# A change to a kernel

A Trainium2 kernel in Tile. Each change is traced through the code before it is run; then its result is given, and at the end why.

## The inputs

From the reference program:

~~~python
kernel_name = 'mk_xattn_ffn_d2_seqx_r8_22d154'
~~~

The reference program's inputs, by name, type and shape:

~~~text
x: float32 [32, 56, 256]
ctx_2048: float32 [32, 1500, 256]
mask_BxS2_bk0: bool [32, 1500]
L0_xattn_decay: float32 []
L0_xattn_W_in: float32 [256, 256]
L0_xattn_b_in: float32 [256]
L0_xattn_W_out: float32 [256, 256]
L0_xattn_b_out: float32 [256]
L0_xattn_gamma: float32 [256]
L0_xattn_beta: float32 [256]
L0_ffn_gate_w: float32 [16, 256]
L0_ffn_w_gate: float32 [16, 176, 256]
L0_ffn_w_up: float32 [16, 176, 256]
L0_ffn_w_down: float32 [16, 256, 176]
L1_ffn_gate_w: float32 [2, 256]
L1_ffn_w_gate: float32 [2, 1024, 256]
L1_ffn_w_up: float32 [2, 1024, 256]
L1_ffn_w_down: float32 [2, 256, 1024]
~~~

## The kernel

This version passes the check below.

~~~python
from contextlib import ExitStack
import concourse.bass as bass
import concourse.tile as tile
from concourse import mybir
from concourse.masks import make_identity
from concourse._compat import with_exitstack
F32 = mybir.dt.float32
U8 = mybir.dt.uint8
AF = mybir.ActivationFunctionType
ALU = mybir.AluOpType
AX = mybir.AxisListType
PSUM = bass.MemoryType.PSUM
DRAM = bass.MemoryType.DRAM
P = 128
B, S, D, T = 32, 56, 256, 1500
KD = D // P
NP = B // 2
GP = 4
NG = NP // GP
TOK = 2 * S
GT = GP * TOK
TA = 11
TM = P * TA
TR = T - TM
NCH = TA + 1
E0, F0, K0 = 16, 176, 6
NF0 = E0 * F0 // P
E1, F1 = 2, 1024
NF1 = E1 * F1 // P
EPS = 1e-5
BIG = 1e30
ISC = 1.0 / 16.0
@with_exitstack
def xattn_ffn_kernel(
    ctx: ExitStack,
    tc: tile.TileContext,
    x: bass.AP,
    cx: bass.AP,
    mask: bass.AP,
    decay: bass.AP,
    w_in: bass.AP,
    b_in: bass.AP,
    w_out: bass.AP,
    b_out: bass.AP,
    gamma: bass.AP,
    beta: bass.AP,
    gw0: bass.AP,
    wg0: bass.AP,
    wu0: bass.AP,
    wd0: bass.AP,
    gw1: bass.AP,
    wg1: bass.AP,
    wu1: bass.AP,
    wd1: bass.AP,
    out: bass.AP,
):
    nc = tc.nc
    V, A, PE, G = nc.vector, nc.scalar, nc.tensor, nc.gpsimd
    const = ctx.enter_context(tc.tile_pool(name="const", bufs=1))
    small = ctx.enter_context(tc.tile_pool(name="small", bufs=3))
    rows = ctx.enter_context(tc.tile_pool(name="rows", bufs=2))
    cpool = ctx.enter_context(tc.tile_pool(name="ctx", bufs=4))
    dram = ctx.enter_context(tc.tile_pool(name="scratch", bufs=1, space=DRAM))
    ident = const.tile([P, P], F32, name="ident")
    make_identity(nc, ident)
    flip = const.tile([P, P], F32, name="flip")
    G.memset(flip, 0.0)
    G.affine_select(
        out=flip, in_=flip, compare_op=ALU.not_equal, fill=1.0,
        base=-(P - 1), pattern=[[1, P]], channel_multiplier=1,
    )
    ones = const.tile([P, P], F32, name="ones")
    G.memset(ones, 1.0)
    eps = const.tile([P, 1], F32, name="eps")
    G.memset(eps, EPS)
    xr = const.tile([P, NP, D], F32, name="xr")
    G.memset(xr, 0.0)
    gw0_sb = const.tile([P, KD, E0], F32, name="gw0_sb")
    gw1_sb = const.tile([P, KD, E1], F32, name="gw1_sb")
    xnp = const.tile([P, KD, NP * P], F32, name="xnp")
    def load_ctx(b):
        c = cpool.tile([P, NCH, D], F32, tag="ctx", name=f"ctx{b}")
        nc.sync.dma_start(
            out=c[:, 0:TA, :], in_=cx[b, 0:TM, :].rearrange("(p j) d -> p j d", j=TA)
        )
        nc.sync.dma_start(out=c[0:TR, TA, :], in_=cx[b, TM:T, :])
        return c
    def chunk(j):
        return P if j < TA else TR
    def norm_scales(src, n):
        st = small.tile([P, GP, 6], F32, tag="st", name="st")
        mv = small.tile([P, GP, 2], F32, tag="mv", name="mv")
        rs = small.tile([P, GP], F32, tag="rs", name="rs")
        for q in range(n):
            V.bn_stats(out=st[:, q, :], in_=src[:, q, :])
            V.bn_aggr(out=mv[:, q, :], in_=st[:, q, :])
        A.activation(rs[:, :n], mv[:, :n, 1], AF.Sqrt, bias=eps)
        V.reciprocal(rs[:, :n], rs[:, :n])
        return mv, rs
    def norm(dst, src, n):
        mv, rs = norm_scales(src, n)
        for q in range(n):
            V.tensor_scalar(
                dst[:, q, :], src[:, q, :], mv[:, q, 0:1], rs[:, q : q + 1],
                ALU.subtract, ALU.mult,
            )
    with tc.tile_pool(name="w0", bufs=1) as w0p:
        wg0_sb = w0p.tile([P, KD, E0 * F0], F32, name="wg0_sb")
        wu0_sb = w0p.tile([P, KD, E0 * F0], F32, name="wu0_sb")
        wd0_sb = w0p.tile([P, NF0, D], F32, name="wd0_sb")
        with tc.tile_pool(name="p1", bufs=1) as p1, tc.tile_pool(
            name="p1_ps", bufs=2, space=PSUM
        ) as ps, tc.tile_pool(name="p1_acc", bufs=1, space=PSUM) as psa:
            kd = p1.tile([1, 4], F32, name="kd")
            nc.sync.dma_start(out=kd[:, 0:1], in_=decay)
            V.scalar_tensor_tensor(
                kd[:, 1:2], kd[:, 0:1], -1.0, kd[:, 0:1], ALU.mult, ALU.min
            )
            A.activation(kd[:, 1:2], kd[:, 1:2], AF.Exp)
            V.tensor_scalar(kd[:, 2:3], kd[:, 1:2], 1.0, None, ALU.add)
            V.reciprocal(kd[:, 2:3], kd[:, 2:3])
            V.tensor_scalar(kd[:, 3:4], kd[:, 0:1], 0.0, kd[:, 1:2], ALU.is_ge, ALU.max)
            V.tensor_tensor(kd[:, 3:4], kd[:, 3:4], kd[:, 2:3], ALU.mult)
            crow = p1.tile([1, T], F32, name="crow")
            V.tensor_tensor_scan(
                crow, kd[:, 3:4].to_broadcast([1, T]), ones[0:1, 0:1].to_broadcast([1, T]), 0.0,
                ALU.mult, ALU.add,
            )
            ccol = p1.tile([P, NCH], F32, name="ccol")
            xv = x.rearrange("(p h) s d -> h s p d", h=2)
            for h in range(2):
                nc.scalar.dma_start(out=xr[64 * h : 64 * h + S, :, :], in_=xv[h])
            nc.scalar.dma_start(out=gw0_sb, in_=gw0)
            nc.scalar.dma_start(out=gw1_sb, in_=gw1)
            win_sb = p1.tile([P, KD, D], F32, name="win_sb")
            wout_sb = p1.tile([P, KD, D], F32, name="wout_sb")
            bin_sb = p1.tile([P, KD], F32, name="bin_sb")
            bout_sb = p1.tile([1, D], F32, name="bout_sb")
            gam = p1.tile([P, D], F32, name="gam")
            bet = p1.tile([P, D], F32, name="bet")
            nc.scalar.dma_start(out=win_sb, in_=w_in)
            nc.scalar.dma_start(out=wout_sb, in_=w_out)
            nc.scalar.dma_start(out=bin_sb, in_=b_in)
            nc.scalar.dma_start(out=bout_sb, in_=b_out)
            nc.scalar.dma_start(out=gam, in_=gamma.partition_broadcast(P))
            nc.scalar.dma_start(out=bet, in_=beta.partition_broadcast(P))
            cz = p1.tile([P, NCH, 2 * B - 1], F32, name="cz")
            G.memset(cz, 0.0)
            cr = ps.tile([P, 512], F32, tag="ps", name="cr")
            crv = crow[:, TR:T].rearrange("o (p j) -> o j p", j=TA)
            for j in range(TA):
                PE.matmul(
                    cr[:, j : j + 1], lhsT=crv[:, j, :], rhs=ones[0:1, 0:1], start=True, stop=True
                )
            PE.matmul(
                cr[0:TR, TA : TA + 1], lhsT=crow[:, 0:TR], rhs=ones[0:1, 0:1],
                start=True, stop=True,
            )
            V.tensor_copy(ccol[:, 0:TA], cr[:, 0:TA])
            V.tensor_copy(ccol[0:TR, TA : TA + 1], cr[0:TR, TA : TA + 1])
            cf = ps.tile([P, 512], F32, tag="ps", name="cf")
            PE.matmul(cf[:, 0:TA], lhsT=flip, rhs=ccol[:, 0:TA], start=True, stop=True)
            for j in range(TA):
                V.tensor_copy(cz[:, j, B - 1 : B], cf[:, TA - 1 - j : TA - j])
            cg = ps.tile([P, 512], F32, tag="ps", name="cg")
            PE.matmul(
                cg[0:TR, 0:1], lhsT=flip[0:TR, P - TR : P], rhs=ccol[0:TR, TA : TA + 1],
                start=True, stop=True,
            )
            V.tensor_copy(cz[0:TR, TA, B - 1 : B], cg[0:TR, 0:1])
            acc = psa.tile([P, D], F32, name="acc")
            ncq = NCH // 4
            w0_after = {12: (wg0_sb, wg0), 18: (wu0_sb, wu0), 24: (wd0_sb, wd0)}
            for b in range(B):
                c = load_ctx(b)
                if b in w0_after:
                    sb, w = w0_after[b]
                    nc.sync.dma_start(out=sb, in_=w)
                for m in range(ncq):
                    for g in range(4):
                        j = 4 * m + g
                        r = chunk(j)
                        PE.matmul(
                            acc[32 * g : 32 * g + 32, :],
                            lhsT=cz[0:r, j, B - 1 - b : 2 * B - 1 - b],
                            rhs=c[0:r, j, :],
                            start=(b == 0 and m == 0),
                            stop=(b == B - 1 and m == ncq - 1),
                        )
            xn0 = p1.tile([P, NP, D], F32, name="xn0")
            for g in range(NG):
                gs = slice(GP * g, GP * g + GP)
                norm(xn0[:, gs, :], xr[:, gs, :], GP)
                for p in range(GP * g, GP * g + GP):
                    G.tensor_tensor(xr[:, p, :], xr[:, p, :], bet, ALU.add)
            sel4 = p1.tile([P, B], F32, name="sel4")
            V.tensor_reduce(sel4, ident.rearrange("p (g b) -> p b g", b=B), AX.X, ALU.add)
            selb = p1.tile([B, B, 64], F32, name="selb")
            V.tensor_copy(selb, ident[0:B, 0:B].unsqueeze(2).to_broadcast([B, B, 64]))
            selbf = selb.rearrange("q b s -> q (b s)")
            cs = p1.tile([P, 1], F32, name="cs")
            V.tensor_reduce(cs, cz[:, :, B - 1], AX.X, ALU.add)
            cp = ps.tile([P, 512], F32, tag="ps", name="cp")
            PE.matmul(cp[:, 0:1], lhsT=ones, rhs=cs, start=True, stop=True)
            call = p1.tile([P, 1], F32, name="call")
            V.tensor_copy(call, cp[:, 0:1])
            bcol = p1.tile([P, KD], F32, name="bcol")
            V.tensor_scalar(bcol, bin_sb, call, 1.0 / T, ALU.mult, ALU.mult)
            acc_sb = p1.tile([P, D], F32, name="acc_sb")
            V.tensor_copy(acc_sb, acc)
            sp = ps.tile([P, 512], F32, tag="ps", name="sp")
            for k in range(KD):
                PE.matmul(
                    sp[:, k * B : (k + 1) * B], lhsT=acc_sb[:, k * P : (k + 1) * P], rhs=sel4,
                    start=True, stop=True,
                )
            s_sb = p1.tile([P, KD, B], F32, name="s_sb")
            V.tensor_copy(s_sb.rearrange("p k b -> p (k b)"), sp[:, 0 : KD * B])
            hp = ps.tile([P, 512], F32, tag="ps", name="hp")
            h_sb = p1.tile([P, KD, B], F32, name="h_sb")
            for e in range(KD):
                for k in range(KD):
                    PE.matmul(
                        hp[:, e * B : (e + 1) * B],
                        lhsT=win_sb[:, k, e * P : (e + 1) * P], rhs=s_sb[:, k, :],
                        start=(k == 0), stop=(k == KD - 1),
                    )
            for e in range(KD):
                V.tensor_scalar(
                    h_sb[:, e, :], hp[:, e * B : (e + 1) * B], 1.0 / T, bcol[:, e : e + 1],
                    ALU.mult, ALU.add,
                )
            mp = ps.tile([P, 512], F32, tag="ps", name="mp")
            for k in range(KD):
                PE.matmul(
                    mp[0:B, 0:D], lhsT=h_sb[:, k, :], rhs=wout_sb[:, k, :],
                    start=(k == 0), stop=False,
                )
            PE.matmul(mp[0:B, 0:D], lhsT=ones[0:1, 0:B], rhs=bout_sb, start=False, stop=True)
            m_sb = p1.tile([B, D], F32, name="m_sb")
            V.tensor_copy(m_sb, mp[0:B, 0:D])
            for g in range(NG):
                gs = slice(GP * g, GP * g + GP)
                for p in range(GP * g, GP * g + GP):
                    bp = ps.tile([P, 512], F32, tag="ps", name="bp")
                    PE.matmul(
                        bp[:, 0:D], lhsT=selbf[:, p * P : (p + 1) * P], rhs=m_sb,
                        start=True, stop=True,
                    )
                    V.tensor_tensor(xn0[:, p, :], xn0[:, p, :], bp[:, 0:D], ALU.add)
                norm(xn0[:, gs, :], xn0[:, gs, :], GP)
                for p in range(GP * g, GP * g + GP):
                    G.tensor_tensor(xn0[:, p, :], xn0[:, p, :], gam, ALU.mult)
                    V.tensor_tensor(xr[:, p, :], xr[:, p, :], xn0[:, p, :], ALU.add)
        ctxs = {b: load_ctx(b) for b in range(4)}
        def normed_rows(g):
            xn = rows.tile([P, GP, D], F32, tag="xn", name="xn")
            norm(xn, xr[:, GP * g : GP * g + GP, :], GP)
            return xn
        def experts(g, pools, nf, ne, xnT, wg, wu, wd, weight):
            wk, pgu, py = pools
            ys = [py.tile([P, GT], F32, tag=f"y{k}", name=f"y{k}") for k in range(KD)]
            hs = {}
            for i in range(nf + 1):
                if i < nf:
                    gp = pgu.tile([P, GT], F32, tag="gp", name="gp")
                    up = pgu.tile([P, GT], F32, tag="up", name="up")
                    for w, o in ((wg, gp), (wu, up)):
                        for k in range(KD):
                            PE.matmul(
                                o, lhsT=w[:, k, i * P : (i + 1) * P], rhs=xnT[:, k, :],
                                start=(k == 0), stop=(k == KD - 1),
                            )
                    sg = wk.tile([P, GT], F32, tag="sg", name="sg")
                    A.activation(sg, gp, AF.Silu)
                    V.tensor_tensor(sg, sg, up, ALU.mult)
                    hh = wk.tile([P, GT], F32, tag="hh", name="hh")
                    V.tensor_tensor(hh, sg, weight(i), ALU.mult)
                    hs[i] = hh
                if i > 0:
                    hh = hs.pop(i - 1)
                    for k in range(KD):
                        PE.matmul(
                            ys[k], lhsT=wd[:, i - 1, k * P : (k + 1) * P], rhs=hh,
                            start=(i == 1), stop=(i == nf),
                        )
            return ys
        def add_back(g, ys, yT, pm):
            for k in range(KD):
                A.copy(
                    yT[:, k, :].rearrange("p (b s) -> p b s", s=64)[:, :, 0:S],
                    ys[k].rearrange("p (b s) -> p b s", s=S),
                )
            for q in range(GP):
                tp = pm.tile([P, 512], F32, tag="pm", name="tp")
                for k in range(KD):
                    PE.transpose(
                        tp[:, k * P : (k + 1) * P], yT[:, k, q * P : (q + 1) * P], ident
                    )
                p = GP * g + q
                V.tensor_tensor(xr[:, p, :], xr[:, p, :], tp[:, 0:D], ALU.add)
        def group_T(wk, pm, xn):
            xnT = wk.tile([P, KD, GT], F32, tag="xnT", name="xnT")
            for q in range(GP):
                tp = pm.tile([P, 512], F32, tag="pm", name="tp")
                for k in range(KD):
                    PE.transpose(
                        tp[:, k * P : (k + 1) * P], xn[:, q, k * P : (k + 1) * P], ident
                    )
                for k in range(KD):
                    V.tensor_copy(
                        xnT[:, k, q * TOK : (q + 1) * TOK].rearrange("p (h s) -> p h s", s=S),
                        tp[:, k * P : (k + 1) * P].rearrange("p (h s) -> p h s", s=64)[:, :, 0:S],
                    )
            return xnT
        def gate_probs(pm, xnT, gw, ne):
            lp = pm.tile([P, 512], F32, tag="pm", name="lp")
            for q in range(GP):
                for k in range(KD):
                    PE.matmul(
                        lp[0:TOK, q * ne : (q + 1) * ne],
                        lhsT=xnT[:, k, q * TOK : (q + 1) * TOK], rhs=gw[:, k, :],
                        start=(k == 0), stop=(k == KD - 1),
                    )
            lv = lp[0:TOK, 0 : GP * ne].rearrange("p (q e) -> p q e", e=ne)
            mx = small.tile([TOK, GP], F32, tag="mx", name="mx")
            V.tensor_reduce(mx, lv, AX.X, ALU.max)
            pr = small.tile([TOK, GP, ne + 2], F32, tag=f"pr{ne}", name="pr")
            V.memset(pr[:, :, ne : ne + 2], -1.0)
            pv = pr[:, :, 0:ne]
            V.tensor_tensor(pv, lv, mx.unsqueeze(2).to_broadcast([TOK, GP, ne]), ALU.subtract)
            A.activation(pv, pv, AF.Exp)
            V.tensor_reduce(mx, pv, AX.X, ALU.add)
            V.reciprocal(mx, mx)
            V.tensor_tensor(pv, pv, mx.unsqueeze(2).to_broadcast([TOK, GP, ne]), ALU.mult)
            return pr
        def spread(g, pm, wk, cw, ne):
            tp = pm.tile([P, 512], F32, tag="pm", name="tp")
            for q in range(GP):
                PE.transpose(tp[0:ne, q * TOK : (q + 1) * TOK], cw[:, q, :], ident[0:TOK, 0:TOK])
            cT = wk.tile([ne, GT], F32, tag="cT", name="cT")
            V.tensor_copy(cT, tp[0:ne, 0:GT])
            cd = dram.tile([ne, GT], F32, tag=f"cw{ne}_{g}", name=f"cw{ne}_{g}")
            nc.sync.dma_start(out=cd, in_=cT)
            return cd
        with tc.tile_pool(name="f0", bufs=2) as wk, tc.tile_pool(
            name="f0y", bufs=1
        ) as yp, tc.tile_pool(name="f0c", bufs=6) as cwp, tc.tile_pool(
            name="f0_gu", bufs=2, space=PSUM
        ) as pgu, tc.tile_pool(name="f0_y", bufs=1, space=PSUM) as py, tc.tile_pool(
            name="f0_m", bufs=2, space=PSUM
        ) as pm:
            yT = yp.tile([P, KD, GP * P], F32, name="yT")
            G.memset(yT, 0.0)
            def route0(g):
                xnT = group_T(wk, pm, normed_rows(g))
                pr = gate_probs(pm, xnT, gw0_sb, E0)
                m8 = small.tile([TOK, GP, 8], F32, tag="m8", name="m8")
                rp = small.tile([TOK, GP, E0 + 2], F32, tag="rp", name="rp")
                for q in range(GP):
                    V.max(out=m8[:, q, :], in_=pr[:, q, 0:E0])
                V.memset(m8[:, :, K0:8], -1.0)
                for q in range(GP):
                    V.match_replace(
                        out=rp[:, q, :], in_to_replace=m8[:, q, :], in_values=pr[:, q, :],
                        imm_value=0.0,
                    )
                cw = small.tile([TOK, GP, E0], F32, tag="cw0", name="cw")
                V.tensor_tensor(cw, pr[:, :, 0:E0], rp[:, :, 0:E0], ALU.subtract)
                return xnT, spread(g, pm, wk, cw, E0)
            def weight0(cd):
                def one(i):
                    t = cwp.tile([P, GT], F32, tag="cwb", name="cwb")
                    r = 0
                    while r < P:
                        e = (i * P + r) // F0
                        n = min(P, (e + 1) * F0 - i * P) - r
                        nc.sync.dma_start(
                            out=t[r : r + n, :], in_=cd[e, :].partition_broadcast(n)
                        )
                        r += n
                    return t
                return one
            routed = route0(0)
            for g in range(NG):
                ahead = route0(g + 1) if g + 1 < NG else None
                xnT, cd = routed
                ys = experts(
                    g, (wk, pgu, py), NF0, E0, xnT, wg0_sb, wu0_sb, wd0_sb, weight0(cd)
                )
                add_back(g, ys, yT, pm)
                xn = normed_rows(g)
                for q in range(GP):
                    tp = pm.tile([P, 512], F32, tag="pm", name="tp")
                    for k in range(KD):
                        PE.transpose(
                            tp[:, k * P : (k + 1) * P], xn[:, q, k * P : (k + 1) * P], ident
                        )
                    p = GP * g + q
                    A.copy(
                        xnp[:, :, p * P : (p + 1) * P],
                        tp[:, 0:D].rearrange("p (k c) -> p k c", c=P),
                    )
                routed = ahead
    w1p = ctx.enter_context(tc.tile_pool(name="w1", bufs=1))
    wg1_sb = w1p.tile([P, KD, E1 * F1], F32, name="wg1_sb")
    wu1_sb = w1p.tile([P, KD, E1 * F1], F32, name="wu1_sb")
    wd1_sb = w1p.tile([P, NF1, D], F32, name="wd1_sb")
    for sb, w in ((wg1_sb, wg1), (wu1_sb, wu1), (wd1_sb, wd1)):
        nc.gpsimd.dma_start(out=sb, in_=w)
    widths = [512, 512, T - 1024]
    with tc.tile_pool(name="at", bufs=1) as at, tc.tile_pool(
        name="ctxT", bufs=3
    ) as ctp, tc.tile_pool(name="at2", bufs=2) as at2, tc.tile_pool(
        name="at_tr", bufs=2, space=PSUM
    ) as ptr, tc.tile_pool(name="at_sc", bufs=3, space=PSUM) as psc, tc.tile_pool(
        name="at_pt", bufs=2, space=PSUM
    ) as ppt, tc.tile_pool(name="at_o", bufs=1, space=PSUM) as po:
        def transposed(b):
            c = ctxs[b]
            cT = ctp.tile([P, KD, T], F32, tag="cT", name="cT")
            for k in range(KD):
                for n in range(3):
                    tp = ptr.tile([P, 512], F32, tag="tr", name="tp")
                    for jj in range(4):
                        r = chunk(4 * n + jj)
                        PE.transpose(
                            tp[:, jj * P : jj * P + r],
                            c[0:r, 4 * n + jj, k * P : (k + 1) * P],
                            ident[0:r, 0:r],
                        )
                    dst = cT[:, k, 512 * n : 512 * n + widths[n]]
                    if n == 1:
                        V.tensor_copy(dst, tp[:, 0 : widths[n]])
                    else:
                        A.copy(dst, tp[:, 0 : widths[n]])
            return cT
        def mask_terms(p):
            mu = at.tile([P, T], U8, tag="mu", name="mu")
            for h in range(2):
                nc.sync.dma_start(
                    out=mu[64 * h : 64 * h + 64, :], in_=mask[2 * p + h, :].partition_broadcast(64)
                )
            mf = at2.tile([P, T], F32, tag="mf", name="mf")
            G.tensor_scalar(
                mf[:, 0:TM].rearrange("q (j p) -> q j p", p=P),
                mu[:, 0:TM].rearrange("q (p j) -> q j p", j=TA),
                -1.0, BIG, ALU.add, ALU.mult,
            )
            G.tensor_scalar(mf[:, TM:T], mu[:, TM:T], -1.0, BIG, ALU.add, ALU.mult)
            return mf
        def scores(p, cTs, mf):
            sc = at2.tile([P, T], F32, tag="sc", name="sc")
            mx3 = small.tile([P, 4], F32, tag="mx3", name="mx3")
            for n in range(3):
                w = widths[n]
                cols = slice(512 * n, 512 * n + w)
                sp = psc.tile([P, 512], F32, tag="sp", name="sp")
                for k in range(KD):
                    for h in range(2):
                        PE.matmul(
                            sp[64 * h : 64 * h + 64, 0:w],
                            lhsT=xnp[:, k, p * P + 64 * h : p * P + 64 * h + 64],
                            rhs=cTs[h][:, k, cols],
                            start=(k == 0), stop=(k == KD - 1),
                        )
                V.tensor_tensor_reduce(
                    out=sc[:, cols], in0=sp[:, 0:w], in1=mf[:, cols], scale=1.0,
                    scalar=-3.0e38, op0=ALU.add, op1=ALU.max, accum_out=mx3[:, n : n + 1],
                )
            V.tensor_reduce(mx3[:, 3:4], mx3[:, 0:3], AX.X, ALU.max)
            return sc, mx3
        def attend(p, sc, mx3):
            nb = small.tile([P, 3], F32, tag="nb", name="nb")
            V.tensor_scalar(nb[:, 0:1], mx3[:, 3:4], -ISC, None, ALU.mult)
            A.activation(sc, sc, AF.Exp, bias=nb[:, 0:1], scale=ISC, accum_out=nb[:, 1:2])
            V.reciprocal(nb[:, 1:2], nb[:, 1:2])
            V.tensor_scalar(nb[:, 2:3], mx3[:, 3:4], -0.5 * BIG, None, ALU.is_gt)
            V.tensor_tensor(nb[:, 2:3], nb[:, 2:3], nb[:, 1:2], ALU.mult)
            pT = at.tile([P, NCH, P], F32, tag="pT", name="pT")
            for n in range(3):
                tp = ppt.tile([P, 512], F32, tag="pt", name="tp")
                for jj in range(4):
                    j = 4 * n + jj
                    r = chunk(j)
                    PE.transpose(
                        tp[0:r, jj * P : (jj + 1) * P], sc[:, j * P : j * P + r], ident
                    )
                full = 4 if n < 2 else 3
                V.tensor_copy(
                    pT[:, 4 * n : 4 * n + full, :].rearrange("p j c -> p (j c)"),
                    tp[:, 0 : full * P],
                )
                if full < 4:
                    V.tensor_copy(pT[0:TR, TA, :], tp[0:TR, 3 * P : 4 * P])
            op = po.tile([P, D], F32, tag="op", name="op")
            for j in range(NCH):
                r = chunk(j)
                for h in range(2):
                    PE.matmul(
                        op[64 * h : 64 * h + 64, :],
                        lhsT=pT[0:r, j, 64 * h : 64 * h + 64],
                        rhs=ctxs[2 * p + h][0:r, j, :],
                        start=(j == 0), stop=(j == NCH - 1),
                    )
            V.scalar_tensor_tensor(
                xr[:, p, :], op, nb[:, 2:3], xr[:, p, :], ALU.mult, ALU.add
            )
        mf = mask_terms(0)
        cTs = [transposed(0), transposed(1)]
        for p in range(NP):
            sc, mx3 = scores(p, cTs, mf)
            if p + 1 < NP:
                mf = mask_terms(p + 1)
                cTs = [transposed(2 * p + 2), transposed(2 * p + 3)]
            attend(p, sc, mx3)
            for h in range(2):
                del ctxs[2 * p + h]
                if 2 * p + h + 4 < B:
                    ctxs[2 * p + h + 4] = load_ctx(2 * p + h + 4)
    ov = out.rearrange("(p h) s d -> h s p d", h=2)
    with tc.tile_pool(name="f1", bufs=2) as wk, tc.tile_pool(
        name="f1y", bufs=1
    ) as yp, tc.tile_pool(name="f1c", bufs=2) as cwp, tc.tile_pool(
        name="f1_gu", bufs=2, space=PSUM
    ) as pgu, tc.tile_pool(name="f1_y", bufs=1, space=PSUM) as py, tc.tile_pool(
        name="f1_m", bufs=2, space=PSUM
    ) as pm:
        yT = yp.tile([P, KD, GP * P], F32, name="yT1")
        G.memset(yT, 0.0)
        def route1(g):
            xnT = group_T(wk, pm, normed_rows(g))
            pr = gate_probs(pm, xnT, gw1_sb, E1)
            cw = small.tile([TOK, GP, E1], F32, tag="cw1", name="cw")
            V.tensor_tensor(cw[:, :, 0:1], pr[:, :, 0:1], pr[:, :, 1:2], ALU.is_ge)
            V.tensor_tensor(cw[:, :, 1:2], pr[:, :, 1:2], pr[:, :, 0:1], ALU.is_gt)
            V.tensor_tensor(cw, cw, pr[:, :, 0:E1], ALU.mult)
            cd = spread(g, pm, wk, cw, E1)
            ws = []
            for e in range(E1):
                t = cwp.tile([P, GT], F32, tag=f"cwb{e}", name=f"cwb{e}")
                nc.sync.dma_start(out=t, in_=cd[e, :].partition_broadcast(P))
                ws.append(t)
            return xnT, ws
        routed = route1(0)
        for g in range(NG):
            ahead = route1(g + 1) if g + 1 < NG else None
            xnT, ws = routed
            ys = experts(
                g, (wk, pgu, py), NF1, E1, xnT, wg1_sb, wu1_sb, wd1_sb,
                lambda i: ws[i // (F1 // P)],
            )
            add_back(g, ys, yT, pm)
            for h in range(2):
                nc.sync.dma_start(
                    out=ov[h][:, GP * g : GP * g + GP, :],
                    in_=xr[64 * h : 64 * h + S, GP * g : GP * g + GP, :],
                )
            routed = ahead
def _halves(w):
    return w.reshape(KD, P, -1).transpose(1, 0, 2)
def kernel(**inputs):
    import numpy as np
    import concourse.bacc as bacc
    from concourse.bass_utils import run_bass_kernel_spmd
    a = {k: np.asarray(v) for k, v in inputs.items()}
    def up(w, n):
        return _halves(w.reshape(n, D).T)
    def down(w, n):
        return w.transpose(0, 2, 1).reshape(n // P, P, D).transpose(1, 0, 2)
    feeds = [
        ("x", a["x"]),
        ("cx", a["ctx_2048"]),
        ("mask", a["mask_BxS2_bk0"]),
        ("decay", a["L0_xattn_decay"].reshape(1, 1)),
        ("w_in", _halves(a["L0_xattn_W_in"].T)),
        ("b_in", a["L0_xattn_b_in"].reshape(KD, P).T),
        ("w_out", _halves(a["L0_xattn_W_out"].T)),
        ("b_out", a["L0_xattn_b_out"].reshape(1, D)),
        ("gamma", a["L0_xattn_gamma"]),
        ("beta", a["L0_xattn_beta"]),
        ("gw0", _halves(a["L0_ffn_gate_w"].T)),
        ("wg0", up(a["L0_ffn_w_gate"], E0 * F0)),
        ("wu0", up(a["L0_ffn_w_up"], E0 * F0)),
        ("wd0", down(a["L0_ffn_w_down"], E0 * F0)),
        ("gw1", _halves(a["L1_ffn_gate_w"].T)),
        ("wg1", up(a["L1_ffn_w_gate"], E1 * F1)),
        ("wu1", up(a["L1_ffn_w_up"], E1 * F1)),
        ("wd1", down(a["L1_ffn_w_down"], E1 * F1)),
    ]
    nc = bacc.Bacc("TRN2", target_bir_lowering=False, num_devices=1)
    arrays, args = {}, []
    for name, v in feeds:
        v = np.ascontiguousarray(v)
        arrays[f"in_{name}"] = v
        args.append(
            nc.dram_tensor(
                f"in_{name}", v.shape, mybir.dt.from_np(v.dtype), kind="ExternalInput"
            ).ap()
        )
    args.append(nc.dram_tensor("out_0", (B, S, D), F32, kind="ExternalOutput").ap())
    with tile.TileContext(nc) as tc:
        xattn_ffn_kernel(tc, *args)
    r = run_bass_kernel_spmd(nc, [arrays], core_ids=[0])
    return r.results[0]["out_0"]
~~~

## The check

Each version is built for the chip and then run in the instruction-level simulator with its race detector on. The run must end, and the outputs must be finite and agree with the reference within bounds. A version can fail by a data race, a semaphore race, a deadlock, NaN or inf, wrong values, a read of memory that it has not written, or a refusal by the build. The simulator fills memory that was never written with NaN and refuses most reads of bytes that still belong to an earlier tile. Tile gives a tile its slot at its first write; tiles of one tag take their slots in the order in which the code first writes them, while other ready work may be reordered; a deadlock over slots is found when the kernel is built.

## Change 1, to the kernel above

~~~diff
--- before.py
+++ after.py
@@ -19,10 +19,13 @@
 NG = NP // GP
 TOK = 2 * S
 GT = GP * TOK
-TA = 11
-TM = P * TA
-TR = T - TM
-NCH = TA + 1
+NCH = 12
+TP = T // NCH
+Q = 32
+NE = D // Q
+TS = 112
+NCTX = 6
+QT = [min(Q, TP - Q * a) for a in range(4)]
 E0, F0, K0 = 16, 176, 6
 NF0 = E0 * F0 // P
 E1, F1 = 2, 1024
@@ -59,7 +62,7 @@
     const = ctx.enter_context(tc.tile_pool(name="const", bufs=1))
     small = ctx.enter_context(tc.tile_pool(name="small", bufs=3))
     rows = ctx.enter_context(tc.tile_pool(name="rows", bufs=2))
-    cpool = ctx.enter_context(tc.tile_pool(name="ctx", bufs=4))
+    cpool = ctx.enter_context(tc.tile_pool(name="ctx", bufs=NCTX))
     dram = ctx.enter_context(tc.tile_pool(name="scratch", bufs=1, space=DRAM))
     ident = const.tile([P, P], F32, name="ident")
     make_identity(nc, ident)
@@ -77,16 +80,17 @@
     G.memset(xr, 0.0)
     gw0_sb = const.tile([P, KD, E0], F32, name="gw0_sb")
     gw1_sb = const.tile([P, KD, E1], F32, name="gw1_sb")
-    xnp = const.tile([P, KD, NP * P], F32, name="xnp")
+    xd = dram.tile([D, NP, P], F32, name="xd")
+    seen = set()
     def load_ctx(b):
         c = cpool.tile([P, NCH, D], F32, tag="ctx", name=f"ctx{b}")
-        nc.sync.dma_start(
-            out=c[:, 0:TA, :], in_=cx[b, 0:TM, :].rearrange("(p j) d -> p j d", j=TA)
-        )
-        nc.sync.dma_start(out=c[0:TR, TA, :], in_=cx[b, TM:T, :])
+        if b < NCTX and b not in seen:
+            seen.add(b)
+            G.memset(c[3 * Q : P], 0.0)
+        cb = cx[b].rearrange("(p j) d -> p j d", j=NCH)
+        nc.sync.dma_start(out=c[0:TS], in_=cb[0:TS])
+        nc.sync.dma_start(out=c[TS:TP], in_=cb[TS:TP])
         return c
-    def chunk(j):
-        return P if j < TA else TR
     def norm_scales(src, n):
         st = small.tile([P, GP, 6], F32, tag="st", name="st")
         mv = small.tile([P, GP, 2], F32, tag="mv", name="mv")
@@ -147,27 +151,20 @@
             cz = p1.tile([P, NCH, 2 * B - 1], F32, name="cz")
             G.memset(cz, 0.0)
             cr = ps.tile([P, 512], F32, tag="ps", name="cr")
-            crv = crow[:, TR:T].rearrange("o (p j) -> o j p", j=TA)
-            for j in range(TA):
+            crv = crow.rearrange("o (p j) -> o j p", j=NCH)
+            for j in range(NCH):
                 PE.matmul(
-                    cr[:, j : j + 1], lhsT=crv[:, j, :], rhs=ones[0:1, 0:1], start=True, stop=True
-                )
+                    cr[0:TP, j : j + 1], lhsT=crv[:, j, :], rhs=ones[0:1, 0:1],
+                    start=True, stop=True,
+                )
+            V.tensor_copy(ccol[0:TP, :], cr[0:TP, 0:NCH])
+            cf = ps.tile([P, 512], F32, tag="ps", name="cf")
             PE.matmul(
-                cr[0:TR, TA : TA + 1], lhsT=crow[:, 0:TR], rhs=ones[0:1, 0:1],
+                cf[0:TP, 0:NCH], lhsT=flip[0:TP, P - TP : P], rhs=ccol[0:TP, :],
                 start=True, stop=True,
             )
-            V.tensor_copy(ccol[:, 0:TA], cr[:, 0:TA])
-            V.tensor_copy(ccol[0:TR, TA : TA + 1], cr[0:TR, TA : TA + 1])
-            cf = ps.tile([P, 512], F32, tag="ps", name="cf")
-            PE.matmul(cf[:, 0:TA], lhsT=flip, rhs=ccol[:, 0:TA], start=True, stop=True)
-            for j in range(TA):
-                V.tensor_copy(cz[:, j, B - 1 : B], cf[:, TA - 1 - j : TA - j])
-            cg = ps.tile([P, 512], F32, tag="ps", name="cg")
-            PE.matmul(
-                cg[0:TR, 0:1], lhsT=flip[0:TR, P - TR : P], rhs=ccol[0:TR, TA : TA + 1],
-                start=True, stop=True,
-            )
-            V.tensor_copy(cz[0:TR, TA, B - 1 : B], cg[0:TR, 0:1])
+            for j in range(NCH):
+                V.tensor_copy(cz[0:TP, j, B - 1 : B], cf[0:TP, NCH - 1 - j : NCH - j])
             acc = psa.tile([P, D], F32, name="acc")
             ncq = NCH // 4
             w0_after = {12: (wg0_sb, wg0), 18: (wu0_sb, wu0), 24: (wd0_sb, wd0)}
@@ -179,11 +176,10 @@
                 for m in range(ncq):
                     for g in range(4):
                         j = 4 * m + g
-                        r = chunk(j)
                         PE.matmul(
                             acc[32 * g : 32 * g + 32, :],
-                            lhsT=cz[0:r, j, B - 1 - b : 2 * B - 1 - b],
-                            rhs=c[0:r, j, :],
+                            lhsT=cz[0:TP, j, B - 1 - b : 2 * B - 1 - b],
+                            rhs=c[0:TP, j, :],
                             start=(b == 0 and m == 0),
                             stop=(b == B - 1 and m == ncq - 1),
                         )
@@ -195,9 +191,6 @@
                     G.tensor_tensor(xr[:, p, :], xr[:, p, :], bet, ALU.add)
             sel4 = p1.tile([P, B], F32, name="sel4")
             V.tensor_reduce(sel4, ident.rearrange("p (g b) -> p b g", b=B), AX.X, ALU.add)
-            selb = p1.tile([B, B, 64], F32, name="selb")
-            V.tensor_copy(selb, ident[0:B, 0:B].unsqueeze(2).to_broadcast([B, B, 64]))
-            selbf = selb.rearrange("q b s -> q (b s)")
             cs = p1.tile([P, 1], F32, name="cs")
             V.tensor_reduce(cs, cz[:, :, B - 1], AX.X, ALU.add)
             cp = ps.tile([P, 512], F32, tag="ps", name="cp")
@@ -243,16 +236,18 @@
                 gs = slice(GP * g, GP * g + GP)
                 for p in range(GP * g, GP * g + GP):
                     bp = ps.tile([P, 512], F32, tag="ps", name="bp")
-                    PE.matmul(
-                        bp[:, 0:D], lhsT=selbf[:, p * P : (p + 1) * P], rhs=m_sb,
-                        start=True, stop=True,
-                    )
+                    for h in range(2):
+                        PE.matmul(
+                            bp[64 * h : 64 * h + 64, 0:D],
+                            lhsT=ident[0:B, 2 * p + h : 2 * p + h + 1].to_broadcast([B, 64]),
+                            rhs=m_sb, start=True, stop=True,
+                        )
                     V.tensor_tensor(xn0[:, p, :], xn0[:, p, :], bp[:, 0:D], ALU.add)
                 norm(xn0[:, gs, :], xn0[:, gs, :], GP)
                 for p in range(GP * g, GP * g + GP):
                     G.tensor_tensor(xn0[:, p, :], xn0[:, p, :], gam, ALU.mult)
                     V.tensor_tensor(xr[:, p, :], xr[:, p, :], xn0[:, p, :], ALU.add)
-        ctxs = {b: load_ctx(b) for b in range(4)}
+        ctxs = {b: load_ctx(b) for b in range(NCTX)}
         def normed_rows(g):
             xn = rows.tile([P, GP, D], F32, tag="xn", name="xn")
             norm(xn, xr[:, GP * g : GP * g + GP, :], GP)
@@ -396,10 +391,10 @@
                         PE.transpose(
                             tp[:, k * P : (k + 1) * P], xn[:, q, k * P : (k + 1) * P], ident
                         )
-                    p = GP * g + q
-                    A.copy(
-                        xnp[:, :, p * P : (p + 1) * P],
-                        tp[:, 0:D].rearrange("p (k c) -> p k c", c=P),
+                    xt = wk.tile([P, KD, P], F32, tag="xt", name="xt")
+                    A.copy(xt, tp[:, 0:D].rearrange("p (k c) -> p k c", c=P))
+                    nc.sync.dma_start(
+                        out=xd[:, GP * g + q, :].rearrange("(k p) c -> p k c", p=P), in_=xt
                     )
                 routed = ahead
     w1p = ctx.enter_context(tc.tile_pool(name="w1", bufs=1))
@@ -408,116 +403,108 @@
     wd1_sb = w1p.tile([P, NF1, D], F32, name="wd1_sb")
     for sb, w in ((wg1_sb, wg1), (wu1_sb, wu1), (wd1_sb, wd1)):
         nc.gpsimd.dma_start(out=sb, in_=w)
-    widths = [512, 512, T - 1024]
     with tc.tile_pool(name="at", bufs=1) as at, tc.tile_pool(
-        name="ctxT", bufs=3
+        name="ctxT", bufs=4
     ) as ctp, tc.tile_pool(name="at2", bufs=2) as at2, tc.tile_pool(
-        name="at_tr", bufs=2, space=PSUM
-    ) as ptr, tc.tile_pool(name="at_sc", bufs=3, space=PSUM) as psc, tc.tile_pool(
-        name="at_pt", bufs=2, space=PSUM
-    ) as ppt, tc.tile_pool(name="at_o", bufs=1, space=PSUM) as po:
-        def transposed(b):
-            c = ctxs[b]
-            cT = ctp.tile([P, KD, T], F32, tag="cT", name="cT")
-            for k in range(KD):
-                for n in range(3):
-                    tp = ptr.tile([P, 512], F32, tag="tr", name="tp")
-                    for jj in range(4):
-                        r = chunk(4 * n + jj)
-                        PE.transpose(
-                            tp[:, jj * P : jj * P + r],
-                            c[0:r, 4 * n + jj, k * P : (k + 1) * P],
-                            ident[0:r, 0:r],
-                        )
-                    dst = cT[:, k, 512 * n : 512 * n + widths[n]]
-                    if n == 1:
-                        V.tensor_copy(dst, tp[:, 0 : widths[n]])
-                    else:
-                        A.copy(dst, tp[:, 0 : widths[n]])
+        name="at_sc", bufs=1, space=PSUM
+    ) as psc, tc.tile_pool(name="at_pt", bufs=2, space=PSUM) as ppt, tc.tile_pool(
+        name="at_o", bufs=2, space=PSUM
+    ) as po:
+        def transposed(b, n):
+            cT = ctp.tile([P, NCH, NE // 2, Q], F32, tag="cT", name="cT")
+            V.transpose(
+                out=cT.rearrange("p j e q -> p j (e q)"),
+                in_=ctxs[b][:, :, P * n : P * n + P],
+            )
             return cT
+        def queries(p):
+            xq = at2.tile([P, NE, P], F32, tag="xq", name="xq")
+            for a in range(4):
+                nc.sync.dma_start(
+                    out=xq[Q * a : Q * a + Q, :, :],
+                    in_=xd[:, p, :].rearrange("(e q) c -> q e c", q=Q),
+                )
+            return xq
         def mask_terms(p):
             mu = at.tile([P, T], U8, tag="mu", name="mu")
             for h in range(2):
                 nc.sync.dma_start(
                     out=mu[64 * h : 64 * h + 64, :], in_=mask[2 * p + h, :].partition_broadcast(64)
                 )
-            mf = at2.tile([P, T], F32, tag="mf", name="mf")
+            mf = at.tile([P, NCH, TP], F32, tag="mf", name="mf")
             G.tensor_scalar(
-                mf[:, 0:TM].rearrange("q (j p) -> q j p", p=P),
-                mu[:, 0:TM].rearrange("q (p j) -> q j p", j=TA),
-                -1.0, BIG, ALU.add, ALU.mult,
-            )
-            G.tensor_scalar(mf[:, TM:T], mu[:, TM:T], -1.0, BIG, ALU.add, ALU.mult)
+                mf, mu.rearrange("q (p j) -> q j p", j=NCH), -1.0, BIG, ALU.add, ALU.mult
+            )
             return mf
-        def scores(p, cTs, mf):
-            sc = at2.tile([P, T], F32, tag="sc", name="sc")
-            mx3 = small.tile([P, 4], F32, tag="mx3", name="mx3")
-            for n in range(3):
-                w = widths[n]
-                cols = slice(512 * n, 512 * n + w)
-                sp = psc.tile([P, 512], F32, tag="sp", name="sp")
-                for k in range(KD):
-                    for h in range(2):
+        def scores(p, cTs, xq, mf):
+            sps = [psc.tile([P, 512], F32, tag=f"sp{a}", name=f"sp{a}") for a in range(4)]
+            for e in range(NE):
+                for h in range(2):
+                    for a in range(4):
                         PE.matmul(
-                            sp[64 * h : 64 * h + 64, 0:w],
-                            lhsT=xnp[:, k, p * P + 64 * h : p * P + 64 * h + 64],
-                            rhs=cTs[h][:, k, cols],
-                            start=(k == 0), stop=(k == KD - 1),
+                            sps[a][64 * h : 64 * h + 64, 0 : NCH * QT[a]],
+                            lhsT=xq[Q * a : Q * a + Q, e, 64 * h : 64 * h + 64],
+                            rhs=cTs[e // 4][h][Q * a : Q * a + Q, :, e % 4, 0 : QT[a]],
+                            start=(e == 0), stop=(e == NE - 1),
                         )
+            sc = at2.tile([P, NCH, TP], F32, tag="sc", name="sc")
+            mx = small.tile([P, 5], F32, tag="mx", name="mx")
+            for a in range(4):
+                cols = slice(Q * a, Q * a + QT[a])
                 V.tensor_tensor_reduce(
-                    out=sc[:, cols], in0=sp[:, 0:w], in1=mf[:, cols], scale=1.0,
-                    scalar=-3.0e38, op0=ALU.add, op1=ALU.max, accum_out=mx3[:, n : n + 1],
-                )
-            V.tensor_reduce(mx3[:, 3:4], mx3[:, 0:3], AX.X, ALU.max)
-            return sc, mx3
-        def attend(p, sc, mx3):
+                    out=sc[:, :, cols],
+                    in0=sps[a][:, 0 : NCH * QT[a]].rearrange("p (j q) -> p j q", j=NCH),
+                    in1=mf[:, :, cols], scale=1.0,
+                    scalar=-3.0e38, op0=ALU.add, op1=ALU.max, accum_out=mx[:, a : a + 1],
+                )
+            V.tensor_reduce(mx[:, 4:5], mx[:, 0:4], AX.X, ALU.max)
+            return sc, mx
+        def softmax(sc, mx):
             nb = small.tile([P, 3], F32, tag="nb", name="nb")
-            V.tensor_scalar(nb[:, 0:1], mx3[:, 3:4], -ISC, None, ALU.mult)
+            V.tensor_scalar(nb[:, 0:1], mx[:, 4:5], -ISC, None, ALU.mult)
             A.activation(sc, sc, AF.Exp, bias=nb[:, 0:1], scale=ISC, accum_out=nb[:, 1:2])
             V.reciprocal(nb[:, 1:2], nb[:, 1:2])
-            V.tensor_scalar(nb[:, 2:3], mx3[:, 3:4], -0.5 * BIG, None, ALU.is_gt)
+            V.tensor_scalar(nb[:, 2:3], mx[:, 4:5], -0.5 * BIG, None, ALU.is_gt)
             V.tensor_tensor(nb[:, 2:3], nb[:, 2:3], nb[:, 1:2], ALU.mult)
+            return nb
+        def turned(sc):
             pT = at.tile([P, NCH, P], F32, tag="pT", name="pT")
             for n in range(3):
                 tp = ppt.tile([P, 512], F32, tag="pt", name="tp")
                 for jj in range(4):
-                    j = 4 * n + jj
-                    r = chunk(j)
-                    PE.transpose(
-                        tp[0:r, jj * P : (jj + 1) * P], sc[:, j * P : j * P + r], ident
-                    )
-                full = 4 if n < 2 else 3
-                V.tensor_copy(
-                    pT[:, 4 * n : 4 * n + full, :].rearrange("p j c -> p (j c)"),
-                    tp[:, 0 : full * P],
-                )
-                if full < 4:
-                    V.tensor_copy(pT[0:TR, TA, :], tp[0:TR, 3 * P : 4 * P])
-            op = po.tile([P, D], F32, tag="op", name="op")
+                    PE.transpose(tp[0:TP, jj * P : (jj + 1) * P], sc[:, 4 * n + jj, :], ident)
+                A.copy(
+                    pT[0:TP, 4 * n : 4 * n + 4, :].rearrange("p j c -> p (j c)"), tp[0:TP, :]
+                )
+            return pT
+        def attend(p, pT, nb):
+            op = po.tile([P, 512], F32, tag="op", name="op")
             for j in range(NCH):
-                r = chunk(j)
                 for h in range(2):
                     PE.matmul(
-                        op[64 * h : 64 * h + 64, :],
-                        lhsT=pT[0:r, j, 64 * h : 64 * h + 64],
-                        rhs=ctxs[2 * p + h][0:r, j, :],
+                        op[64 * h : 64 * h + 64, 0:D],
+                        lhsT=pT[0:TP, j, 64 * h : 64 * h + 64],
+                        rhs=ctxs[2 * p + h][0:TP, j, :],
                         start=(j == 0), stop=(j == NCH - 1),
                     )
             V.scalar_tensor_tensor(
-                xr[:, p, :], op, nb[:, 2:3], xr[:, p, :], ALU.mult, ALU.add
-            )
-        mf = mask_terms(0)
-        cTs = [transposed(0), transposed(1)]
-        for p in range(NP):
-            sc, mx3 = scores(p, cTs, mf)
-            if p + 1 < NP:
-                mf = mask_terms(p + 1)
-                cTs = [transposed(2 * p + 2), transposed(2 * p + 3)]
-            attend(p, sc, mx3)
+                xr[:, p, :], op[:, 0:D], nb[:, 2:3], xr[:, p, :], ALU.mult, ALU.add
+            )
             for h in range(2):
                 del ctxs[2 * p + h]
-                if 2 * p + h + 4 < B:
-                    ctxs[2 * p + h + 4] = load_ctx(2 * p + h + 4)
+                if 2 * p + h + NCTX < B:
+                    ctxs[2 * p + h + NCTX] = load_ctx(2 * p + h + NCTX)
+        with tc.manual_schedule(engines={mybir.EngineType.PE}):
+            before = None
+            for p in range(NP):
+                xq, mf = queries(p), mask_terms(p)
+                cTs = [[transposed(2 * p + h, n) for h in range(2)] for n in range(2)]
+                sc, mx = scores(p, cTs, xq, mf)
+                nb = softmax(sc, mx)
+                if before:
+                    attend(*before)
+                before = (p, turned(sc), nb)
+            attend(*before)
     ov = out.rearrange("(p h) s d -> h s p d", h=2)
     with tc.tile_pool(name="f1", bufs=2) as wk, tc.tile_pool(
         name="f1y", bufs=1
~~~

### Trace

1. The hunks, in order.
- Constants: NCH=12, TP=125, Q=32, NE=8, TS=112, NCTX=6, QT=[32,32,32,29].
- Pool `ctx`: bufs 4 to 6.
- `xnp` gives way to DRAM `xd` [256,16,128]. `load_ctx` gains `seen`, a memset of `c[96:128]`, and DMAs into partitions 0:112 and 112:125.
- Decay columns `cr`, `ccol`, `cf`, `cz` on 125 partitions; `cg` removed.
- `acc` matmuls read `c[0:TP]`.
- `selb` removed; `bp` written by two matmuls with a broadcast `ident` column as lhsT.
- `ctxs` preloads 6 tiles.
- FFN0 tail: tag `xt` in `wk`, DMA into `xd`.
- Attention: pools resized; `transposed` uses `V.transpose`; `queries` added; `scores`, `turned`, `attend` rewritten; tag `mx` reused; PE under `manual_schedule`.

2. Layout. `cb = cx[b].rearrange("(p j) d -> p j d", j=NCH)` gives token t = 12p + j, and 125·12 = 1500. The DMAs write partitions 0..111 and 112..124. No DMA writes partitions 125..127; only `G.memset(c[3 * Q : P], 0.0)` does.

3. When does the memset run? The guard is `if b < NCTX and b not in seen`.
- First-phase loop `for b in range(B): c = load_ctx(b)`: b=0 memsets and adds 0; b=1..5 likewise, so `seen` = {0..5}. For b=6..31 the test `b < NCTX` is false.
- `ctxs = {b: load_ctx(b) for b in range(NCTX)}`: each call makes a new tile through `cpool.tile`, and b=0..5 are already in `seen`, so no memset runs.
- Loads from `attend`, b=6..31: no memset.

Every ctx tile of the attention phase therefore has partitions 125..127 unwritten under its own name. The zeros there were written under the first-phase tiles ctx0..ctx5.

4. Who reads those partitions? The first phase reads `c[0:TP, j, :]` and `attend` reads `ctxs[2 * p + h][0:TP, j, :]`; both stop at partition 124. `transposed` has `in_=ctxs[b][:, :, P * n : P * n + P]`, all 128 partitions. For p=0, h=0, n=0 the source is the second ctx0 tile, the 33rd of tag "ctx". Its slot held first-phase tiles, and the last writer of partitions 125..127 was one of the six memset tiles.

Does the slice `0 : QT[a]` close this? For a=3 it keeps 29 columns, so transposed columns 29..31 never reach a matmul. That limits use of the result, while the transpose still reads the bytes. The simulator refuses most reads of bytes that still belong to an earlier tile, zeros included. This read occurs on every schedule, at the first `V.transpose` of pair 0.

5. Can the build stop earlier on SBUF? Bytes per partition in the first phase:
- const: ident, flip, ones 1536; eps 32; xr 16384; gw0 128; gw1 32; total 18112.
- ctx 6·12288 = 73728; rows 2·4096 = 8192; small about 3·1152 ≈ 3500.
- w0: 3·22528 = 67584.
- p1: crow 6016, win and wout 4096, bout 1024, gam and bet 2048, cz 3040, xn0 16384, acc_sb 1024, m_sb 1024, s_sb and h_sb 512, sel4 128, small columns about 200; about 35500.

The sum is about 206600. The Trainium skill, "SBUF — State Buffer", gives about 208 KiB usable, leaving about 6 KiB.

6. FFN0 phase: fixed 103500, w0 67584, `wk` 2·(3584 + 1792·3 + 1024) = 19968, yT 4096, cwb 6·1792 = 10752. The total is about 205900.

Attention phase: fixed 103500, w1 49152, `at` 1504 + 6016 + 6144 = 13664, ctxT 4·6144 = 24576, `at2` 2·(4096 + 6016) = 20224. The total is about 211100, within 5 KiB, so `small` is added in bytes: st 96, mv 32, rs 32, mx 32, pr16 288, m8 128, rp 288, cw0 256, nb 32, pr2 64, cw1 32 make 1280, times 3 is 3840. Fixed becomes 18112 + 73728 + 8192 + 3840 = 103872 and the total 211488, which is about 1300 under the limit. It fits, narrowly.

7. PSUM in attention: sp0..sp3 take 4 banks, `pt` 2, `op` 2, all 8. The widest score output is 12·32 = 384 columns, under 512. The Trainium skill, "PSUM — Partial Sum Buffer", warns that different row tiles may not write one bank together. Row tile a, with operands at partition 32a, writes only `sps[a]`. The two h halves use quadrants 0–1 and 2–3, so each `start=(e == 0)` clears its own bits.

8. Operand legality. The Trainium skill, "VectorE: DVE Perf Modes", states that the DVE transpose works on independent 32×32 blocks, SBUF to SBUF. `cT[32a+q, j, e, r]` then holds feature 128n+32e+q of token partition 32a+r. `xq[32a+q, e]` holds feature 32e+q from `xd`. For e=5, `cTs[1]` with e%4=1 gives features 160..191, which agrees. The memset starts at partition 96. On a stride-0 lhsT the Trainium skill does not say, so the verdict does not rest on it.

9. Decay weights. `flip[0:125, 3:128]` is 1 where p + m + 3 = 127, so m = 124 − p. `cz[m, j]` = `crow[12(124−m) + 11 − j]` = `crow[1499 − t]`: m=0, j=0 gives 1499, and m=124, j=11 gives 0. `cs` reads all 128 partitions of `cz`, which `G.memset(cz, 0.0)` covers.

10. Slots under fixed PE order: scores(0), turned(0), scores(1), attend(0), turned(1), and so on.
- ctx: pairs 0–2 are preloaded. `attend(0)` frees two slots for pair 3, which scores(3) needs only later.
- cT: four per pair, freed by scores(p).
- pT has one slot, and attend(p−1) precedes turned(p) on PE.
- nb needs two of three slots; sc(p−1) is freed by turned(p−1).

No cycle forms.

11. `xd` is written for pairs 0..15 in FFN0, all 128 columns each, from `xt`, and Tile orders the `queries` reads after those writes. The removed `xnp` and `selb` have no remaining readers. `turned` writes and copies only `tp[0:TP]`, and `sc` columns 0..124 are covered by the four QT slices.

12. Weighing. The arithmetic, banks and slots hold. A build refusal from the thin SBUF margin or the broadcast lhsT is possible, and no printed line shows one. The read in step 4 is certain once the run reaches attention. The forecast is that the first `V.transpose` is refused for reading partitions 125..127 of a ctx tile, which still belong to an earlier tile.

Verdict before the run: it reads memory that it has not written, or goes out of bounds (chance of passing: 4 in 100).

### Result

The version read memory that it had not written, or went out of bounds.

~~~text
RuntimeError: Attempt to read data for sbuf tensor ctx0_933 (id: 91) accessed memory that's potentially conflicting with
  - ctx2_193 (line 86, id: 28)
~~~

## Trying a fix

Steps 3 and 4 found it: `ctx0_933` (id 91) is the second ctx0, the 33rd tile of its tag; 32 mod 6 gives the slot of `ctx2_193` (id 28), whose memset still owns partitions 125..127. Each tile needs its own zeros, so the `seen` guard goes.

~~~diff
--- before.py
+++ after.py
@@ -82,10 +82,7 @@
     gw1_sb = const.tile([P, KD, E1], F32, name="gw1_sb")
     xd = dram.tile([D, NP, P], F32, name="xd")
-    seen = set()
     def load_ctx(b):
         c = cpool.tile([P, NCH, D], F32, tag="ctx", name=f"ctx{b}")
-        if b < NCTX and b not in seen:
-            seen.add(b)
-            G.memset(c[3 * Q : P], 0.0)
+        G.memset(c[3 * Q : P], 0.0)
         cb = cx[b].rearrange("(p j) d -> p j d", j=NCH)
         nc.sync.dma_start(out=c[0:TS], in_=cb[0:TS])
~~~

Every ctx tile now gets partitions 96..127 zeroed before its two DMAs refill 96..124, so `V.transpose` reads only bytes of its own tile. No space is added. The new Pool memsets wait for slots that the `acc` matmuls or `attend` free, and no earlier PE work waits on them, so no cycle is visible. The remaining risk is a fault in the rewritten attention, which the first error stopped from running; the layout recounts correctly. Chance of passing: 86 in 100.

The patched version passed the check.

The run confirms that zeros written under each tile's own name end the refusal and that the rest passes in the simulator; the patched version was not run on a chip. The patch cures the fault that the check names: each `V.transpose` now reads bytes that its own tile has written. It changes no output value, because `0 : QT[a]` drops what the padding becomes. "Each tile needs its own zeros" is too wide: first-phase tiles are read only as `c[0:TP, j, :]`. The 32 memsets there, and the wait of both DMAs behind them, could go by zeroing only tiles loaded for attention. The one-time memset is given up.

## Why change 1 failed

The rule comes from the check: most reads of bytes that still belong to an earlier tile are refused, zeros included.

Before the change, the DMAs of `load_ctx` filled all 128 partitions of the first 11 chunks and `0:TR` of the last, and the readers took `c[0:r, ...]`, so nothing outside a tile's own writes was read.

By the code only the checker objects: the bytes read are the old zeros, and `0 : QT[a]` excludes the padding's columns for a=3. A chip was not run.

The trace in hindsight. The forecast was right. Step 4 decided it, building on step 3.

The attention sum recounts to 211488 bytes. Step 5 took `small` at 3·1152 bytes, and the first two sums used that; with step 6's 3840 they are about 207000 and 206300, still under about 208 KiB. The sums rest on assumed 32-byte padding per partition. Step 10 rested on a guess that `manual_schedule` holds PE to the written order.

The failing version built and ran, which settles the doubts over SBUF margin and the broadcast lhsT for the builder. The patched version keeps the layout, banks, attention loop and rotating ctx slots, so its pass agrees with the conclusions of steps 7 to 11, in the simulator only, and the build found no cycle over slots with the added memsets. The pass does not test the guess in step 10. The trace named no second fault, and the run of the patched version showed none.

To carry over. When a change pads a rotating pool tile with a one-time memset, list the partitions that each new tile writes under its own name and compare them with the widest read, even one whose extra result is discarded. Zeros left by an earlier tile in the same slot do not count as written.
